# A change to a kernel

A Trainium2 kernel in raw Bass. Each change is traced through the code before it is run; then its result is given, and at the end why.

## The inputs

From the reference program:

~~~python
kernel_name = 'mk_hybrid_d1_jaxref_r4_739cc8'
~~~

The reference program's inputs, by name, type and shape:

~~~text
L0_attn_a_x: float32 [8, 512, 256]
L0_attn_a_attn_W: float32 [256, 512]
L0_attn_a_attn_b: float32 [512]
L0_attn_a_freq_W: float32 [512, 64]
L0_attn_a_freq_b: float32 [64]
L0_attn_a_out_W: float32 [128, 256]
L0_attn_a_out_b: float32 [256]
L0_attn_a_proj_W: float32 [256, 256]
L0_attn_a_proj_b: float32 [256]
L0_attn_a_identity: float32 [256]
L0_attn_b_Wq: float32 [256, 256]
L0_attn_b_Wk: float32 [256, 256]
L0_attn_b_Wv: float32 [256, 256]
L0_attn_b_Wo: float32 [256, 256]
L0_attn_b_gamma: float32 [16]
L0_attn_b_beta: float32 [16]
L0_ffn_Wg: float32 [256, 1024]
L0_ffn_bg: float32 [1024]
L0_ffn_Wu: float32 [256, 1024]
L0_ffn_bu: float32 [1024]
L0_ffn_Wd: float32 [1024, 256]
L0_ffn_bd: float32 [256]
L0_ffn_Wq: float32 [256, 512]
L0_ffn_keys: float32 [4, 64, 2, 64]
L0_ffn_down_embed: float32 [1024, 256]
L0_ffn_up_embed: float32 [1024, 256]
~~~

## The kernel

This version passes the check below. Parts that the changes do not touch are left out, as marked.

~~~python
from contextlib import ExitStack
import math
import concourse.bass as bass
from concourse import mybir
F32 = mybir.dt.float32
F32R = mybir.dt.float32r
BF16 = mybir.dt.bfloat16
U32 = mybir.dt.uint32
ACT = mybir.ActivationFunctionType
ALU = mybir.AluOpType
AX = mybir.AxisListType
P = 128
B, T, C = 8, 512, 256
KC = C // P
TJ = T // P
NF = 64
# ... lines 17 to 20 left out
DCD, NEXP, H, NKEYS, KPH = 1024, 1024, 4, 64, 8
FC = DCD // P
NHI = NEXP // NKEYS
ROWS = 96
HEADS, FEAT = 16, 16
LN_EPS = 1e-5
BIAS = {}
# ... lines 28 to 32 left out
START = 1
class Named:
    pass
class ScanSignals:
    def __init__(self, sem, tag):
        self.all = [sem(f"{tag}_{n}") for n in (
            "stats_ready mv_ready var_eps rstd_ready xn_ready xT_psum xT_ready z_psum v_ready gs_ready "
            "f_psum whole_ready turns_ready wave_ready peak_ready peak_eps scale_ready y_ready y_psum "
            "proj_psum x_added "
        ).split()]
        (self.stats_ready, self.mv_ready, self.var_eps, self.rstd_ready, self.xn_ready, self.xT_psum,
         self.xT_ready, self.z_psum, self.v_ready, self.gs_ready, self.f_psum, self.whole_ready,
         self.turns_ready, self.wave_ready, self.peak_ready, self.peak_eps, self.scale_ready, self.y_ready,
         self.y_psum, self.proj_psum, self.x_added) = self.all
class FfnSignals:
    def __init__(self, sem, tag):
        self.all = [sem(f"{tag}_{n}") for n in (
            "stats_ready mv_ready var_eps rstd_ready xn_ready hT_psum hT_ready sim_psum sim_ready "
            "gu_psum gate_ready mid_ready w_psum reach_ready rank_step below_ready expo_ready "
            "total_ready ln_ready digits_ready turned_psum turned_ready ds_psum E_ready masked pool_sum "
            "mix_ready mix_used over_psum x_added mix_step top_ready hot_ready hot_weighted second_ready rest_ready mid_used over_ready "
        ).split()]
        (self.stats_ready, self.mv_ready, self.var_eps, self.rstd_ready, self.xn_ready, self.hT_psum,
         self.hT_ready, self.sim_psum, self.sim_ready, self.gu_psum, self.gate_ready, self.mid_ready,
         self.w_psum, self.reach_ready, self.rank_step, self.below_ready, self.expo_ready, self.total_ready,
         self.ln_ready, self.digits_ready, self.turned_psum, self.turned_ready, self.ds_psum, self.E_ready,
         self.masked, self.pool_sum, self.mix_ready, self.mix_used, self.over_psum, self.x_added,
         self.mix_step, self.top_ready, self.hot_ready, self.hot_weighted,
         self.second_ready, self.rest_ready, self.mid_used, self.over_ready) = self.all
class AttnSignals:
# ... lines 63 to 73 stand in the diff
def spread(ap, axis, n):
    out = ap.unsqueeze(axis)
    shape = list(out.shape)
    shape[axis] = n
    return out.to_broadcast(shape)
def setup(nc, w, io, sem):
    with ExitStack() as ctx:
        def tmp(name, shape, dt=F32):
            return ctx.enter_context(nc.sbuf_tensor(name, shape, dt))
        bank = [ctx.enter_context(nc.psum_tensor(f"setup_bank{i}", [P, 512], F32)) for i in range(4)]
# ... lines 84 to 105 left out
        loads = [
# ... lines 107 to 126 left out
            (w.gamma[:], io.gamma.partition_broadcast(P)),
            (w.beta[:], io.beta.partition_broadcast(P)),
# ... lines 129 to 133 left out
        for m, src in enumerate((io.b_Wq, io.b_Wk, io.b_Wv, io.b_Wo)):
            loads.append((wrow[:, m], src.rearrange("(r p) c -> p r c", p=P)))
        jobs = []
        def turned(src, dst):
            jobs.append(([(src, None)], P, dst, 1.0))
        for k in range(KC):
            turned(outw[:, k * P:(k + 1) * P], outwT[:, k, :])
            for r in range(KC):
                turned(attnw[:, r, k * P:(k + 1) * P], attnqT[:, k, r * P:(r + 1) * P])
            for h in range(H):
                turned(ffq[:, k, h].rearrange("p q n -> p (q n)"), ffqT[:, h, k * P:(k + 1) * P])
            turned(keys[:, k, :], keysT[:, k, :])
            for e in range(FC):
                turned(de[:, e, k * P:(k + 1) * P], w.deT[:, k, e * P:(e + 1) * P])
            for r in range(2):
                turned(wrow[:, 0, r, k * P:(k + 1) * P], w.wqk[:, k, r * P:(r + 1) * P])
                turned(wrow[:, 1, r, k * P:(k + 1) * P], w.wqk[:, k, C + r * P:C + (r + 1) * P])
                turned(wrow[:, 2, r, k * P:(k + 1) * P], w.wvb[:, k, r * P:(r + 1) * P])
                turned(wrow[:, 3, r, k * P:(k + 1) * P], w.wo[:, k, r * P:(r + 1) * P])
        for half in range(2):
            fw = [freqw[:, 2 * half + k, :] for k in range(KC)]
            cols = slice(half * NF, (half + 1) * NF)
# ... lines 156 to 159 left out
            for name, col in (("gz", bo_col), ("gq", bq_col)):
                at = BIAS[name][0] + half * NF
                jobs.append(([(col[:, k:k + 1], fw[k]) for k in range(KC)], 1, brow[0:1, at:at + NF], 1.0 / TURN))
            if half == 0:
                for d in range(2):
                    at = BIAS["id"][0] + d * NF
                    jobs.append(([(id_col[:, k:k + 1], fw[k]) for k in range(KC)], 1,
                                 brow[0:1, at:at + NF], 1.0 / TURN))
        for q in range(2):
            for h in range(H):
                rows = slice(q * NKEYS, (q + 1) * NKEYS)
                for k in range(KC):
                    jobs.append(([(ffqT[rows, h, k * P:(k + 1) * P],
                                   keysT[rows, h // 2, (h % 2) * NKEYS:(h % 2 + 1) * NKEYS])],
                                 P, w.wsim[:, k, (q * H + h) * NKEYS:(q * H + h + 1) * NKEYS], 1.0))
        with nc.Block() as block:
# ... lines 176 to 188 left out
            def _(pool):
# ... lines 190 to 193 left out
                pool.memset(w.minus_half[:], -0.5)
                pool.memset(w.eps[:], LN_EPS)
# ... lines 196 to 221 left out
            def _(pe):
                pe.wait_ge(loaded, 16 * len(loads))
                pe.wait_ge(ident_ready, 1)
                for n, (products, m, dst, scale) in enumerate(jobs):
# ... lines 226 to 235 left out
                    for k, (lhsT, rhs) in enumerate(products):
# ... lines 237 to 239 left out
            def _(dve):
                for n, (products, m, dst, scale) in enumerate(jobs):
# ... lines 242 to 246 left out
                    else:
                        dve.tensor_scalar(dst, src, scale, None, ALU.mult).then_inc(job_out, 1)
# ... lines 249 to 256 left out
                dve.tensor_scalar(brow[0:1, f0:f0 + NF], fq_row[:], 1.0 / TURN, None, ALU.mult).then_inc(chain, 1)
                dve.tensor_scalar(brow[0:1, f0 + NF:f0 + 2 * NF], fq_row[:], 1.0 / TURN, 0.25,
                                  ALU.mult, ALU.add).then_inc(chain, 1)
# ... lines 260 to 269 left out
def bias(w, name, times=1):
    a, b = BIAS[name]
    return spread(w.bias3[:, a:b], 1, times) if times > 1 else w.bias3[:, a:b]
def scan_attention(nc, w, sem):
    with ExitStack() as ctx:
        def tmp(name, shape, dt=F32):
            return [ctx.enter_context(nc.sbuf_tensor(f"{name}{lane}", shape, dt)) for lane in range(2)]
# ... lines 277 to 284 left out
        whole, turns, wave = tmp("a_whole", [P, T]), tmp("a_turns", [P, T]), tmp("a_wave", [P, T])
        pause = tmp("a_pause", [P, 1])
        peak, scale = tmp("a_peak", [P, TJ]), tmp("a_scale", [P, TJ])
        S = w.scan_signals
# ... lines 289 to 294 left out
        with nc.Block() as block:
            @block.vector
            def _(dve):
                for b in range(B):
                    dve.wait_ge(w.x_loaded[b], 16)
                with dve.Fori(0, ROUNDS) as i:
# ... lines 301 to 308 left out
                    for l in range(2):
                        dve.wait_ge(S.rstd_ready, nth(i, 1, 0, l) + START)
                        for j in range(TJ):
                            dve.tensor_scalar(xn[l][:, j, :], w.x[:, bass.ds(i * 2 * TJ + l * TJ + j, 1), :],
                                              mv[l][:, j, 0:1], rstd[l][:, j:j + 1],
                                              ALU.subtract, ALU.mult).then_inc(S.xn_ready, 1)
# ... lines 315 to 317 left out
                    for s in range(NS):
# ... lines 319 to 322 left out
                        for l in range(2):
# ... lines 324 to 327 left out
                            dve.tensor_scalar(peak[l][:], peak[l][:], 1e-6, None, ALU.add).then_inc(S.peak_eps, 1)
                            dve.wait_ge(S.peak_eps, nth(i, NS, s, l) + START)
                            dve.reciprocal(scale[l][:], peak[l][:]).then_inc(S.scale_ready, 1)
# ... lines 331 to 336 left out
                            else:
                                dve.wait_ge(S.v_ready, nth(i, 1, 0, l) + START)
                                for j in range(TJ):
                                    dve.scalar_tensor_tensor(out=xn[l][:, j, :], in0=zb[l][:, j * C:(j + 1) * C],
                                                             scalar=scale[l][:, j:j + 1], in1=v[l][:, j, :],
                                                             op0=ALU.mult, op1=ALU.mult).then_inc(S.y_ready, 1)
                    for l in range(2):
                        dve.wait_ge(S.proj_psum, nth(i, 1, 0, l) + START)
                        xs = w.x[:, bass.ds((i * 2 + l) * TJ, TJ), :].rearrange("p j c -> p (j c)")
                        dve.tensor_tensor(xs, zb[l][:], xs, ALU.add).then_inc(S.x_added, 1)
            @block.gpsimd
            def _(pool):
                with pool.Fori(0, ROUNDS) as i:
                    for l in range(2):
                        pool.wait_ge(S.mv_ready, i * (2 * TJ) + (l + 1) * TJ + START)
                        pool.wait_ge(S.xn_ready, i * (2 * TJ) + START)
                        pool.tensor_tensor(rstd[l][:], mv[l][:, :, 1], w.eps[:, 0:TJ], ALU.add).then_inc(S.var_eps, 1)
# ... lines 354 to 357 left out
            def _(pe):
# ... lines 359 to 378 left out
                with pe.Fori(0, ROUNDS) as i:
# ... lines 380 to 387 left out
                    for s, n in enumerate(SHIFTS):
                        for l in range(2):
                            pe.wait_ge(S.gs_ready, nth(i, NS, s, l) + START)
                            pe.matmul(fb[l][:], bias(w, "f"), w.ones3b[:], start=True, stop=True)
                            pe.matmul(fb[l][:, 0:n], bias(w, "id"), w.ones3b[:, 0:n], start=False, stop=False,
                                      skip_group_check=True)
# ... lines 394 to 411 left out
                    for l in range(2):
                        pe.wait_ge(S.y_ready, i * (2 * TJ) + (l + 1) * TJ + START)
# ... lines 414 to 419 left out
            def _(act):
                with act.Fori(0, ROUNDS) as i:
# ... lines 422 to 427 left out
                    for s in range(NS):
                        for l in range(2):
                            act.wait_ge(S.f_psum, nth(i, NS, s, l) + START)
                            act.activation(whole[l][:], fb[l][:], ACT.Copy, bias=MAGIC).then_inc(S.whole_ready, 1)
# ... lines 432 to 437 left out
def experts_ffn(nc, w, sem, tag):
    with ExitStack() as ctx:
        def tmp(name, shape, dt=F32):
            return ctx.enter_context(nc.sbuf_tensor(f"{tag}_{name}", shape, dt))
# ... lines 442 to 444 left out
        R = NHI + NKEYS
# ... lines 446 to 469 left out
        scores = tmp("scores", [P, TJ, H, ROWS])
# ... lines 471 to 477 left out
        S = w.ffn_signals[tag]
# ... lines 479 to 481 left out
        with nc.Block() as block:
            @block.vector
            def _(dve):
# ... lines 485 to 493 left out
                def normalise(r):
                    dve.wait_ge(S.rstd_ready, r + 1 + START)
                    for j in range(TJ):
                        dve.tensor_scalar(xn[:, j, :], w.x[:, bass.ds(r * TJ + j, 1), :], mv[:, j, 0:1],
                                          rstd[:, j:j + 1], ALU.subtract, ALU.mult).then_inc(S.xn_ready, 1)
                def a_round(i, last):
# ... lines 500 to 522 left out
                    for t in range(TJ):
# ... lines 524 to 542 left out
                        dve.tensor_tensor(hot_y[t % 2], spread(w.iota_lo[:], 1, H),
                                          spread(idxb[:, 1, of_tile], 2, NKEYS), ALU.is_equal).then_inc(S.hot_ready, 1)
# ... lines 545 to 580 left out
                    dve.tensor_reduce(total[:], row_sum[:], AX.X, ALU.add).then_inc(S.total_ready, 1)
                    link(dve.scalar_tensor_tensor(out=beyond[:], in0=idxb[:, 0], scalar=float(NHI), in1=row_sum[:],
                                                  op0=ALU.is_ge, op1=ALU.mult))
                    with nc.allow_low_precision(reason="whole numbers up to 8, exact in bf16"):
                        dve.tensor_reduce(digits[:].rearrange("p t h r -> p (t h) r")[:, :, 0:NHI], hot_x, AX.X,
                                          ALU.add).then_inc(S.digits_ready, 1)
# ... lines 587 to 606 left out
                    def mix(c):
                        both, last = E[:, c % 2, 0], c == FC - 1
                        dve.wait_ge(S.pool_sum, i * POOL_SUMS + 2 * c + 2 + last + START)
                        dve.tensor_tensor(both, both, E[:, c % 2, 2], ALU.add).then_inc(S.mix_step, 1)
# ... lines 611 to 613 left out
                        dve.tensor_tensor(mixed[c % 2], both, reach[:, c, :], ALU.mult).then_inc(S.mix_ready, 1)
                    dve.wait_ge(S.mid_used, i * FC + FC + START)
                    for c in range(FC):
                        for h in range(H):
                            n = c * H + h
                            dve.wait_ge(S.E_ready, i * (FC * H) + n + 1 + START)
                            dve.scalar_tensor_tensor(out=E[:, c % 2, h], in0=rank_bank[n % 3], scalar=float(KPH),
                                                     in1=E[:, c % 2, h], op0=ALU.is_gt, op1=ALU.mult
                                                     ).then_inc(S.masked, 1)
# ... lines 623 to 632 left out
                    dve.tensor_tensor(xs, acc[:], xs, ALU.add).then_inc(S.x_added, 1)
# ... lines 634 to 639 left out
            def _(pool):
                def deviations(r):
                    pool.wait_ge(S.xn_ready, r * TJ + START)
                    pool.wait_ge(S.mv_ready, r * TJ + TJ + START)
                    pool.tensor_tensor(rstd[:], mv[:, :, 1], w.eps[:, 0:TJ], ALU.add).then_inc(S.var_eps, 1)
                    pool.wait_ge(S.var_eps, r + 1 + START)
                    pool.tensor_tensor(rstd[:], rstd[:], w.minus_half[:, 0:TJ], ALU.pow).then_inc(S.rstd_ready, 1)
                def a_round(i, last):
# ... lines 648 to 655 left out
                    for c in range(FC):
                        for a in (0, 2):
                            pool.wait_ge(S.masked, i * (FC * H) + c * H + a + 2 + START)
# ... lines 659 to 664 left out
                    pool.tensor_tensor(E[:, (FC - 1) % 2, 2], E[:, (FC - 1) % 2, 2], over_row, ALU.add
# ... lines 666 to 671 left out
            def _(pe):
                def turn_x(r):
                    pe.wait_ge(S.xn_ready, r * TJ + TJ + START)
                    pe.wait_ge(S.masked, r * (FC * H) + START)
# ... lines 676 to 689 left out
                def a_round(i, last):
# ... lines 691 to 698 left out
                    for n in range(2):
                        pe.matmul(acc[:, n * 512:(n + 1) * 512], w.ones3[:], bias(w, "bd", 2), start=True, stop=True)
                    def mlp_out(f):
                        pe.wait_ge(S.mid_ready, i * FC + f + 1 + START)
                        for j in range(TJ):
                            mm = pe.matmul(acc[:, j * C:(j + 1) * C], mid[:, f % 4, j * P:(j + 1) * P], w.wd[:, f, :],
                                           start=False, stop=True, skip_group_check=True)
# ... lines 706 to 719 left out
                    def turn_digits(h):
                        if h >= 2:
                            pe.wait_ge(S.rest_ready, i * H + h - 1 + START)
                        for t in range(TJ):
                            pe.transpose(bk[2 + h % 2][0:ROWS, t * P:(t + 1) * P], scores[:, t, h, :], w.ident[:])
# ... lines 725 to 734 left out
                    def experts(c):
                        pe.wait_ge(S.mix_ready, i * FC + c + 1 + START)
                        for j in range(TJ):
                            mm = pe.matmul(acc[:, j * C:(j + 1) * C], mixed[c % 2][:, j * P:(j + 1) * P],
                                           w.ue[:, c, :], start=False, stop=True, skip_group_check=True)
# ... lines 740 to 744 left out
                    for c in range(FC):
                        for h in range(H):
# ... lines 747 to 749 left out
                            if n >= 3:
                                pe.wait_ge(S.masked, i * (FC * H) + n - 2 + START)
# ... lines 752 to 773 left out
            def _(act):
                def evacuate(r):
                    act.wait_ge(S.hT_psum, r + 1 + START)
                    act.activation(hT[:].rearrange("p k t -> p (k t)"), bk01[:], ACT.Copy).then_inc(S.hT_ready, 1)
                    act.activation(idle[:], w.eps[:, 0:1], ACT.Silu)
# ... lines 779 to 781 left out
                def a_round(i, last):
# ... lines 783 to 786 left out
                    def gates(f):
# ... lines 788 to 790 left out
                        act.activation(gate[:, f % 2, :], bk[4] if f % 2 == 0 else bk[0], ACT.Silu,
                                       bias=w.bg[:, f:f + 1]).then_inc(S.gate_ready, 1)
# ... lines 793 to 801 left out
                    for h in range(H):
                        act.wait_ge(S.turned_psum, i * H + h + 1 + START)
                        act.activation(digitsT[:, h, :], bk[4 + h % 2].bitcast(BF16)[0:ROWS, 0:T], ACT.Copy
# ... lines 805 to 823 left out
class Turns:
    def __init__(self, order, readers, before, each, S):
        self.order, self.reader = order, readers
        self.before, self.each = before, each
        self.S = S
# ... lines 829 to 832 left out
    def filled(self, i, name):
        return self.S.filled, i * len(self.each) + len(self.before) + self.order.index(name) + 1 + START
    def read(self, i, name):
        return self._read_to(i, self.order.index(name))
    def _read_to(self, i, at):
        if at >= 0:
            engine = self.reader[self.order[at][0]]
            extra = self._count(self.order[:at + 1], engine)
        else:
            past = self.each if self.each else self.order
            engine = self.reader[past[at][0]]
            extra = -self._count(past[len(past) + at + 1:], engine)
        signal = self.S.act_read if engine == "act" else self.S.dve_read
        return signal, i * self._count(self.each, engine) + self._count(self.before, engine) + extra + START
    def free(self, i, name):
        at = self.order.index(name) - 3
        if at < 0 and not self.before:
            return None
        return self._read_to(i, at)
def linear_attention(nc, w, sem):
    with ExitStack() as ctx:
        def tmp(name, shape, dt=F32):
            return ctx.enter_context(nc.sbuf_tensor(f"b_{name}", shape, dt))
        def psum(name, n):
            return ctx.enter_context(nc.psum_tensor(f"b_{name}", [P, n], F32))
        QH = 4
        GROUPS = HEADS // QH
        UNITS = 3 * GROUPS
        WIDTH = [512, 384, 384]
        BLOCKS = [[(0, 0)], [(1, 0)], [(2, 0), (3, 256)]]
        NG = 2 * HEADS
        HP = HEADS // 2
        VW = 2 * FEAT
        two = [psum(f"two{n}", 1024) for n in range(3)]
        yT, aux = psum("yT", 512), psum("aux", 512)
        stats, mv, rstd = tmp("stats", [P, TJ, 6]), tmp("mv", [P, TJ, 2]), tmp("rstd", [P, TJ])
        pause = tmp("pause", [P, 1])
# ... lines 870 to 876 stand in the diff
        va = tmp("va", [P, TJ, HEADS, VW])
        U = [tmp(f"U{k}", [P, QH, WIDTH[k]]) for k in range(3)]
        y_heads = tmp("y_heads", [P, T])
        den, inv = tmp("den", [P, TJ, QH]), tmp("inv", [P, TJ, QH])
        S = w.attn_signals
        consts = sem("b_consts")
        readers = {"s": "act", "tq": "dve", "tk": "act", "x": "act", "v": "dve", "o": "act", "p": "dve"}
# ... lines 884 to 890 stand in the diff
        final = Turns(s + [("o", 0), ("p", 0)], readers, prepare, each, S)
        def wide(turns, name):
            return two[turns.place(name)]
        with nc.Block() as block:
            @block.vector
            def _(dve):
# ... lines 897 to 902 left out
                        dve.bn_aggr(mv[:, j, :], stats[:, j, :]).then_inc(S.mv_ready, 1)
                def normalise(r):
                    dve.wait_ge(S.rstd_ready, r + 1 + START)
                    for j in range(TJ):
                        dve.tensor_scalar(xn[:, j, :], w.x[:, bass.ds(r * TJ + j, 1), :], mv[:, j, 0:1],
# ... lines 908 to 922 stand in the diff
                    heads, part = qk[:, t, m * HEADS:(m + 1) * HEADS, :], parts[m][:, t % 2]
                    lo = part[:, :, 1:4:2, :] if m else part[:, :, 2:4, :]
                    dve.tensor_tensor(lo, spread(heads, 2, 2), spread(part[:, :, 0, :], 2, 2), ALU.subtract
                                      ).then_inc(S.lo_ready, 1)
                def turned_q(i, turns, t):
                    dve.wait_ge(*turns.filled(i, ("tq", t)))
                    dve.tensor_copy(qkT[0][:, :, t * P:(t + 1) * P],
                                    wide(turns, ("tq", t))[:].rearrange("p (g c) -> p g c", c=P)).then_inc(S.dve_read, 1)
                def values(i, turns):
                    dve.wait_ge(*turns.filled(i, ("v", 0)))
                    dve.tensor_copy(va[:, :, :, 0:FEAT], wide(turns, ("v", 0))[:].rearrange(
                        "p (t h f) -> p t h f", t=TJ, f=FEAT)).then_inc(S.dve_read, 1)
                def take_outputs(i, g):
                    dve.wait_ge(S.y_psum, i * UNITS + 3 * g + 3 + START)
                    dve.tensor_copy(y_heads[:], yT[:]).then_inc(S.y_copied, 1)
                def divide(i, g):
                    dve.wait_ge(S.y_turned, i * GROUPS + g + 1 + START)
                    y = aux[:].rearrange("p (t h f) -> p t h f", t=TJ, f=VW)
                    dve.tensor_scalar(den[:], y[:, :, :, FEAT], 1e-5, None, ALU.add).then_inc(S.den_step, 1)
                    dve.wait_ge(S.den_step, i * (2 * GROUPS) + 2 * g + 1 + START)
                    dve.reciprocal(inv[:], den[:]).then_inc(S.den_step, 1)
                    dve.wait_ge(S.den_step, i * (2 * GROUPS) + 2 * g + 2 + START)
                    out = xn[:].rearrange("p t (h f) -> p t h f", f=FEAT)[:, :, QH * g:QH * (g + 1), :]
                    dve.tensor_tensor(out, y[:, :, :, 0:FEAT], spread(inv[:], 3, FEAT), ALU.mult
                                      ).then_inc(S.y_ready, 1)
                def a_batch(i, turns, last):
                    for u in range(UNITS):
                        g, k = u // 3, u % 3
                        dve.wait_ge(*turns.read(i, ("s", 2 * u + 1)))
                        for _, at in BLOCKS[k]:
                            diagonal = U[k][:, :, at:at + P]
                            mask = dve.tensor_tensor(diagonal, diagonal, spread(w.tri[:], 1, QH), ALU.mult)
                        mask.then_inc(S.masked, 1)
                        if not last:
                            if u == 0:
# ... lines 958 to 967 stand in the diff
                            if g == 1 and not last:
# ... lines 969 to 986 stand in the diff
                        divide(i, GROUPS - 1)
                    dve.wait_ge(*turns.filled(i, ("p", 0)))
                    xs = w.x[:, bass.ds(i * TJ, TJ), :].rearrange("p j c -> p (j c)")
                    dve.tensor_tensor(xs, wide(turns, ("p", 0))[:], xs, ALU.add).then_inc(S.dve_read, 1)
                rows = w.wqk[:].rearrange("p k (g f) -> p k g f", f=FEAT)
                dve.tensor_reduce(mean[:], rows, AX.X, ALU.add).then_inc(consts, 1)
                dve.memset(va[:], 1.0).then_inc(consts, 1)
                dve.wait_ge(consts, 2)
                dve.scalar_tensor_tensor(out=rows, in0=spread(mean[:], 3, FEAT), scalar=-1.0 / FEAT, in1=rows,
                                         op0=ALU.mult, op1=ALU.add).then_inc(consts, 1)
                moments(0)
# ... lines 998 to 1012 stand in the diff
                a_batch(B - 1, final, last=True)
            @block.gpsimd
            def _(pool):
                def deviations(r):
                    pool.wait_ge(S.xn_ready, r * TJ + START)
                    pool.wait_ge(S.mv_ready, r * TJ + TJ + START)
# ... lines 1019 to 1033 stand in the diff
            def _(pe):
                def claim(i, turns, name):
                    free = turns.free(i, name)
                    if free is not None:
                        pe.wait_ge(*free)
                    return wide(turns, name)
                def turn(out):
                    for k in range(KC):
                        for j in range(TJ):
                            mm = pe.transpose(out[:, k * T + j * P:k * T + (j + 1) * P],
                                              xn[:, j, k * P:(k + 1) * P], w.ident[:])
                    mm.then_inc(S.filled, 1)
                def turn_x(i, turns, r):
                    pe.wait_ge(S.xn_ready, r * TJ + TJ + START)
                    turn(claim(i, turns, ("x", 0)))
                def queries_keys(r, t):
                    for k in range(KC):
                        mm = pe.matmul(aux[:], hT[:, k, t * P:(t + 1) * P], w.wqk[:, k, :],
                                       start=(k == 0), stop=(k == KC - 1))
                    mm.then_inc(S.qk_psum, 1)
                def turn_parts(i, turns, r, n):
                    t, m = n // 2, n % 2
                    out = claim(i, turns, turned[n])
                    pe.wait_ge(S.lo_ready, r * (2 * TJ) + n + 1 + START)
                    for hp in range(HP):
                        mm = pe.transpose(out[:, hp * P:(hp + 1) * P],
                                          parts[m][:, t % 2, 2 * hp:2 * hp + 2].rearrange("p h s f -> p (h s f)"), w.ident[:])
                    mm.then_inc(S.filled, 1)
                def values(i, turns):
                    out = claim(i, turns, ("v", 0))
                    for t in range(TJ):
                        for k in range(KC):
# ... lines 1066 to 1087 stand in the diff
                    if k == 0:
                        pe.wait_ge(S.y_copied, i * GROUPS + g + START)
                    for kb, at in BLOCKS[k]:
                        for j in range(QH):
                            mm = pe.matmul(yT[32 * j:32 * j + 32, kb * P:T], va[:, kb, QH * g + j, :],
                                           U[k][:, j, at:at + T - kb * P], start=(kb == 0), stop=True,
                                           skip_group_check=(kb > 0))
                    mm.then_inc(S.y_psum, 1)
                def turn_outputs(i, g):
                    pe.wait_ge(S.y_copied, i * GROUPS + g + 1 + START)
# ... lines 1098 to 1100 left out
                def project(i, turns):
                    out = claim(i, turns, ("o", 0))
                    pe.wait_ge(S.y_ready, i * GROUPS + GROUPS + START)
                    turn(out)
                    out = claim(i, turns, ("p", 0))
                    pe.wait_ge(*turns.read(i, ("o", 0)))
                    for j in range(TJ):
                        for k in range(KC):
                            mm = pe.matmul(out[:, j * C:(j + 1) * C], hT[:, k, j * P:(j + 1) * P], w.wo[:, k, :],
# ... lines 1110 to 1119 stand in the diff
                        if u % 3 == 0 and u > 0:
                            if not last:
                                pe.wait_ge(S.qk_ready, i * TJ + TJ + (1, TJ, TJ)[u // 3 - 1] + START)
                            pe.wait_ge(S.y_ready, i * GROUPS + u // 3 - 1 + START)
                            turn_outputs(i, u // 3 - 1)
                        if 2 <= u < 2 + TJ and not last:
                            if u == 2:
                                pe.wait_ge(*turns.read(i, ("x", 0)))
# ... lines 1128 to 1136 stand in the diff
                        pe.wait_ge(S.y_ready, i * GROUPS + GROUPS - 1 + START)
                        turn_outputs(i, GROUPS - 1)
                    else:
                        values(i, turns)
                    project(i, turns)
                ACT_READS = len([n for n in each if readers[n[0]] == "act"])
                DVE_READS = len(each) - ACT_READS
# ... lines 1144 to 1146 left out
                for t in range(TJ):
                    if t >= 1:
                        pe.wait_ge(S.qk_ready, t + START)
                    queries_keys(0, t)
                for n in range(2 * TJ):
                    turn_parts(0, start, 0, n)
# ... lines 1153 to 1157 left out
            def _(act):
                def to_hT(i, turns, name):
                    act.wait_ge(*turns.filled(i, name))
                    act.activation(hT[:].rearrange("p k t -> p (k t)"), wide(turns, name)[:], ACT.Copy
                                   ).then_inc(S.act_read, 1)
                def take_qk(r, t):
                    act.wait_ge(S.qk_psum, r * TJ + t + 1 + START)
                    act.wait_ge(S.var_ready, r * TJ + max(t - 1, 0) + START)
                    act.activation(squares[:, t % 2].rearrange("p g f -> p (g f)"), aux[:], ACT.Square, scale=0.25
                                   ).then_inc(S.squared, 1)
# ... lines 1168 to 1174 stand in the diff
                    hi = part[:, :, 0:4:2, :] if m else part[:, :, 0:2, :]
                    heads = qk[:, t, m * HEADS:(m + 1) * HEADS, :]
                    act.activation(hi, spread(heads, 2, 2), ACT.Copy).then_inc(S.hi_ready, 1)
                def turned_k(i, turns, t):
                    act.wait_ge(*turns.filled(i, ("tk", t)))
# ... lines 1180 to 1190 stand in the diff
                        g, k = u // 3, u % 3
                        if u >= 3:
                            act.wait_ge(S.y_psum, i * UNITS + u - 2 + START)
                        for q in range(2):
                            act.wait_ge(*turns.filled(i, ("s", 2 * u + q)))
                            act.activation(U[k][:, 2 * q:2 * q + 2, :], wide(turns, ("s", 2 * u + q))[:].rearrange(
                                "p (h c) -> p h c", c=512)[:, :, 0:WIDTH[k]], ACT.Square, scale=0.25
                                ).then_inc(S.act_read, 1)
                        if u == 2 and not last:
# ... lines 1200 to 1212 stand in the diff
def program(nc, io, phases=("a", "f1", "b", "f2")):
    with ExitStack() as ctx:
        def sb(name, shape, dt=F32):
            return ctx.enter_context(nc.sbuf_tensor(name, shape, dt))
        def sem(name):
# ... lines 1218 to 1221 left out
        w.ones3, w.ones3b = sb("ones3", [3, P], BF16), sb("ones3b", [3, T], BF16)
        w.minus_half, w.eps = sb("minus_half", [P, 32]), sb("eps", [P, 32])
# ... lines 1224 to 1231 left out
        w.gamma, w.beta = sb("gamma", [P, FEAT]), sb("beta", [P, FEAT])
# ... lines 1233 to 1258 left out
def arguments(args, out):
    io = Named()
    (io.x, io.attn_W, io.attn_b, io.freq_W, io.freq_b, io.out_W, io.out_b, io.proj_W, io.proj_b,
     io.identity, io.b_Wq, io.b_Wk, io.b_Wv, io.b_Wo, io.gamma, io.beta, io.Wg, io.bg, io.Wu, io.bu,
# ... lines 1263 to 1293 left out
def kernel(**inputs):
# ... lines 1295 to 1303 left out
    out = nc.dram_tensor("out_x", (B, T, C), F32, kind="ExternalOutput").ap()
    program(nc, arguments(args, out))
    return _run(nc, [arrays], core_ids=[0]).results[0]["out_x"]
~~~

## The check

Each version is built for the chip and then run in the instruction-level simulator with its race detector on. The run must end, and the outputs must be finite and agree with the reference within bounds. A version can fail by a data race, a semaphore race, a deadlock, NaN or inf, wrong values, a read of memory that it has not written, or a refusal by the build. The simulator fills memory that was never written with NaN and refuses most reads of bytes that still belong to an earlier tile.

## Change 1, to the kernel above

~~~diff
--- before.py
+++ after.py
@@ -63,11 +63,12 @@
     def __init__(self, sem, tag):
         self.all = [sem(f"{tag}_{n}") for n in (
             "stats_ready mv_ready var_eps rstd_ready xn_ready qk_psum qk_ready squared var_ready "
-            "rms_step rms_ready feat_step hi_ready lo_ready filled act_read dve_read masked "
+            "head_dev rms_step scaled gamma_step feat_ready hi_ready lo_ready filled act_read dve_read masked "
             "y_psum y_copied y_turned den_step y_ready "
         ).split()]
         (self.stats_ready, self.mv_ready, self.var_eps, self.rstd_ready, self.xn_ready, self.qk_psum,
-         self.qk_ready, self.squared, self.var_ready, self.rms_step, self.rms_ready, self.feat_step,
+         self.qk_ready, self.squared, self.var_ready, self.head_dev, self.rms_step, self.scaled,
+         self.gamma_step, self.feat_ready,
          self.hi_ready, self.lo_ready, self.filled, self.act_read, self.dve_read, self.masked,
          self.y_psum, self.y_copied, self.y_turned, self.den_step,
          self.y_ready) = self.all
@@ -870,7 +871,8 @@
         xn = tmp("xn", [P, TJ, C])
         hT = tmp("hT", [P, KC, T])
         qk = tmp("qk", [P, TJ, NG, FEAT])
-        squares, rms = tmp("squares", [P, 2, NG, FEAT]), tmp("rms", [P, TJ, NG])
+        squares = tmp("squares", [P, 2, NG, FEAT])
+        var, rms, step = tmp("var", [P, TJ * NG]), tmp("rms", [P, TJ * NG]), tmp("step", [P, TJ * NG])
         mean = tmp("mean", [P, KC, NG])
         parts = [tmp("q_parts", [P, 2, HEADS, 4, FEAT]), tmp("k_parts", [P, 2, HEADS, 4, FEAT])]
         qkT = [tmp("qT", [P, HP, T], F32R), tmp("kT", [P, HP, T], F32R)]
@@ -884,7 +886,7 @@
         turned = [(("tq", "tk")[m], t) for t in range(TJ) for m in range(2)]
         prepare = [("x", 0)] + turned + [("v", 0)]
         s = [("s", n) for n in range(2 * UNITS)]
-        each = s[0:6] + [("x", 0)] + s[6:] + turned + [("v", 0), ("o", 0), ("p", 0)]
+        each = s[0:7] + [("x", 0)] + s[7:] + turned + [("v", 0), ("o", 0), ("p", 0)]
         assert len(each) % 3 == 0
         start = Turns(prepare, readers, [], [], S)
         steady = Turns(each, readers, prepare, each, S)
@@ -908,15 +910,24 @@
                                           rstd[:, j:j + 1], ALU.subtract, ALU.mult).then_inc(S.xn_ready, 1)
                 def variance(r, t):
                     dve.wait_ge(S.squared, r * TJ + t + 1 + START)
-                    dve.tensor_reduce(rms[:, t, :], squares[:, t % 2], AX.X, ALU.add).then_inc(S.var_ready, 1)
+                    dve.tensor_reduce(var[:, t * NG:(t + 1) * NG], squares[:, t % 2], AX.X, ALU.add
+                                      ).then_inc(S.var_ready, 1)
+                def head_deviations(r):
+                    dve.wait_ge(S.head_dev, r + 1 + START)
+                    dve.reciprocal(rms[:], rms[:]).then_inc(S.rms_step, 1)
+                    dve.tensor_scalar(var[:], var[:], LN_EPS, None, ALU.add).then_inc(S.rms_step, 1)
+                    dve.wait_ge(S.rms_step, r * 5 + 2 + START)
+                    dve.tensor_tensor(step[:], rms[:], rms[:], ALU.mult).then_inc(S.rms_step, 1)
+                    dve.wait_ge(S.rms_step, r * 5 + 3 + START)
+                    dve.scalar_tensor_tensor(out=step[:], in0=step[:], scalar=-0.5, in1=var[:], op0=ALU.mult,
+                                             op1=ALU.mult).then_inc(S.rms_step, 1)
+                    dve.wait_ge(S.rms_step, r * 5 + 4 + START)
+                    dve.scalar_tensor_tensor(out=rms[:], in0=step[:], scalar=1.5, in1=rms[:], op0=ALU.add,
+                                             op1=ALU.mult).then_inc(S.rms_step, 1)
                 def features(r, t):
-                    dve.wait_ge(S.rms_ready, r * TJ + t + 1 + START)
-                    dve.wait_ge(S.qk_ready, r * TJ + t + 1 + START)
-                    for n, (by, op) in enumerate(((spread(rms[:, t], 2, FEAT), ALU.mult), (spread(w.gamma[:], 1, NG), ALU.mult),
-                                                  (spread(w.beta[:], 1, NG), ALU.add))):
-                        if n >= 1:
-                            dve.wait_ge(S.feat_step, (r * TJ + t) * 3 + n + START)
-                        dve.tensor_tensor(qk[:, t], qk[:, t], by, op).then_inc(S.feat_step, 1)
+                    dve.wait_ge(S.rms_step, r * 5 + 5 + START)
+                    dve.tensor_tensor(qk[:, t], qk[:, t], spread(rms[:, t * NG:(t + 1) * NG], 2, FEAT), ALU.mult
+                                      ).then_inc(S.scaled, 1)
                 def lower_part(r, n):
                     t, m = n // 2, n % 2
                     dve.wait_ge(S.hi_ready, r * (2 * TJ) + n + 1 + START)
@@ -958,10 +969,18 @@
                                 moments(i + 1)
                             if u == 1:
                                 normalise(i + 1)
-                            if 4 <= u < 4 + TJ:
-                                variance(i + 1, u - 4)
+                            if 3 <= u < 3 + TJ:
+                                variance(i + 1, u - 3)
+                            if u == 8:
+                                head_deviations(i + 1)
+                                features(i + 1, 0)
+                                features(i + 1, 1)
+                            if u == 9:
+                                features(i + 1, 2)
+                                features(i + 1, 3)
                             if u >= UNITS - 2:
-                                features(i + 1, u - UNITS + 2)
+                                lower_part(i + 1, 2 * (u - UNITS + 2))
+                                lower_part(i + 1, 2 * (u - UNITS + 2) + 1)
                         if k == 0 and g >= 1:
                             take_outputs(i, g - 1)
                         if k == 1 and g >= 1:
@@ -969,18 +988,15 @@
                                 dve.wait_ge(*turns.filled(i, ("x", 0)))
                             divide(i, g - 1)
                     if not last:
-                        lower_part(i + 1, 0)
-                        lower_part(i + 1, 1)
-                        take_outputs(i, GROUPS - 1)
                         for t in range(TJ):
+                            if t >= 2:
+                                lower_part(i + 1, 2 * t)
+                                lower_part(i + 1, 2 * t + 1)
+                            turned_q(i, turns, t)
+                            if t == 0:
+                                take_outputs(i, GROUPS - 1)
                             if t == 1:
                                 divide(i, GROUPS - 1)
-                            if t + 2 < TJ:
-                                features(i + 1, t + 2)
-                            if t + 1 < TJ:
-                                lower_part(i + 1, 2 * t + 2)
-                                lower_part(i + 1, 2 * t + 3)
-                            turned_q(i, turns, t)
                         values(i, turns)
                     else:
                         take_outputs(i, GROUPS - 1)
@@ -998,15 +1014,15 @@
                 normalise(0)
                 for t in range(TJ):
                     variance(0, t)
+                head_deviations(0)
                 for t in range(TJ):
                     features(0, t)
-                lower_part(0, 0)
-                lower_part(0, 1)
                 for t in range(TJ):
-                    if t + 1 < TJ:
-                        lower_part(0, 2 * t + 2)
-                        lower_part(0, 2 * t + 3)
-                    turned_q(0, start, t)
+                    lower_part(0, 2 * t)
+                    lower_part(0, 2 * t + 1)
+                    if t >= 1:
+                        turned_q(0, start, t - 1)
+                turned_q(0, start, TJ - 1)
                 values(0, start)
                 with dve.Fori(0, B - 1) as i:
                     a_batch(i, steady, last=False)
@@ -1019,15 +1035,15 @@
                     pool.tensor_tensor(rstd[:], mv[:, :, 1], w.eps[:, 0:TJ], ALU.add).then_inc(S.var_eps, 1)
                     pool.wait_ge(S.var_eps, r + 1 + START)
                     pool.tensor_tensor(rstd[:], rstd[:], w.minus_half[:, 0:TJ], ALU.pow).then_inc(S.rstd_ready, 1)
-                def head_deviations(r, t):
-                    pool.wait_ge(S.var_ready, r * TJ + t + 1 + START)
-                    pool.tensor_tensor(rms[:, t], rms[:, t], w.eps[:, 0:NG], ALU.add).then_inc(S.rms_step, 1)
-                    pool.wait_ge(S.rms_step, r * TJ + t + 1 + START)
-                    pool.tensor_tensor(rms[:, t], rms[:, t], w.minus_half[:, 0:NG], ALU.pow).then_inc(S.rms_ready, 1)
                 def a_batch(r):
                     deviations(r)
                     for t in range(TJ):
-                        head_deviations(r, t)
+                        pool.wait_ge(S.scaled, r * TJ + t + 1 + START)
+                        pool.tensor_tensor(qk[:, t], qk[:, t], spread(w.gamma[:], 1, NG), ALU.mult
+                                           ).then_inc(S.gamma_step, 1)
+                        pool.wait_ge(S.gamma_step, r * TJ + t + 1 + START)
+                        pool.tensor_tensor(qk[:, t], qk[:, t], spread(w.beta[:], 1, NG), ALU.add
+                                           ).then_inc(S.feat_ready, 1)
                 with pool.Fori(0, B) as r:
                     a_batch(r)
             @block.tensor
@@ -1066,22 +1082,21 @@
                             mm = pe.matmul(out[:, t * C:(t + 1) * C], hT[:, k, t * P:(t + 1) * P], w.wvb[:, k, :],
                                            start=(k == 0), stop=(k == KC - 1))
                     mm.then_inc(S.filled, 1)
-                def scores(i, turns, u):
+                def scores(i, turns, n):
+                    u, q = n // 2, n % 2
                     g, k = u // 3, u % 3
-                    if u == 0:
+                    if n == 0:
                         pe.wait_ge(S.act_read, i * ACT_READS + 1 + TJ + START)
                         pe.wait_ge(S.dve_read, i * DVE_READS + TJ + 1 + START)
-                    for q in range(2):
-                        out = claim(i, turns, ("s", 2 * u + q))
-                        for j in range(2):
-                            h = QH * g + 2 * q + j
-                            rows = slice(64 * (h % 2), 64 * (h % 2) + 64)
-                            for b, (kb, at) in enumerate(BLOCKS[k]):
-                                mm = pe.matmul(out[:, j * 512 + at:j * 512 + at + T - kb * P],
-                                               qkT[1][rows, h // 2, kb * P:(kb + 1) * P],
-                                               qkT[0][rows, h // 2, kb * P:T],
-                                               start=(b == 0), stop=True, skip_group_check=(b > 0))
-                        mm.then_inc(S.filled, 1)
+                    out = claim(i, turns, ("s", n))
+                    for j in range(2):
+                        h = QH * g + 2 * q + j
+                        rows = slice(64 * (h % 2), 64 * (h % 2) + 64)
+                        for b, (kb, at) in enumerate(BLOCKS[k]):
+                            mm = pe.matmul(out[:, j * 512 + at:j * 512 + at + T - kb * P],
+                                           qkT[1][rows, h // 2, kb * P:(kb + 1) * P], qkT[0][rows, h // 2, kb * P:T],
+                                           start=(b == 0), stop=True, skip_group_check=(b > 0))
+                    mm.then_inc(S.filled, 1)
                 def outputs(i, u):
                     g, k = u // 3, u % 3
                     pe.wait_ge(S.masked, i * UNITS + u + 1 + START)
@@ -1110,10 +1125,15 @@
                                            start=(k == 0), stop=(k == KC - 1))
                     mm.then_inc(S.filled, 1)
                 def a_batch(i, turns, last):
-                    scores(i, turns, 0)
+                    for n in range(3):
+                        scores(i, turns, n)
                     for u in range(UNITS):
-                        if u + 1 < UNITS:
-                            scores(i, turns, u + 1)
+                        for n in (2 * u + 3, 2 * u + 4):
+                            if n < 2 * UNITS:
+                                scores(i, turns, n)
+                        if u == UNITS - 1 and not last:
+                            turn_parts(i, turns, i + 1, 0)
+                            turn_parts(i, turns, i + 1, 1)
                         outputs(i, u)
                         if u == 1 and not last:
                             turn_x(i, turns, i + 1)
@@ -1128,9 +1148,9 @@
                             pe.wait_ge(S.qk_ready, i * TJ + TJ + u - 2 + START)
                             pe.wait_ge(S.y_ready, i * GROUPS + (0 if u == 2 else 1) + START)
                             queries_keys(i + 1, u - 2)
-                    for n in range(0 if last else 2 * TJ):
+                    for n in range(0 if last else 2, 0 if last else 2 * TJ):
                         turn_parts(i, turns, i + 1, n)
-                        if n == 1:
+                        if n == 3:
                             pe.wait_ge(S.y_ready, i * GROUPS + GROUPS - 1 + START)
                             turn_outputs(i, GROUPS - 1)
                     if last:
@@ -1168,7 +1188,7 @@
                     act.activation(qk[:, t].rearrange("p g f -> p (g f)"), aux[:], ACT.Copy).then_inc(S.qk_ready, 1)
                 def upper_part(i, turns, r, n):
                     t, m = n // 2, n % 2
-                    act.wait_ge(S.feat_step, (r * TJ + t + 1) * 3 + START)
+                    act.wait_ge(S.feat_ready, r * TJ + t + 1 + START)
                     if n >= 4:
                         act.wait_ge(*turns.filled(i, turned[n - 4]))
                     part = parts[m][:, t % 2].bitcast(F32R)
@@ -1180,11 +1200,16 @@
                     act.activation(qkT[1][:, :, t * P:(t + 1) * P],
                                    wide(turns, ("tk", t))[:].rearrange("p (g c) -> p g c", c=P), ACT.Copy
                                    ).then_inc(S.act_read, 1)
-                def all_parts(i, turns, r):
-                    for n in range(2 * TJ):
-                        upper_part(i, turns, r, n)
-                        if n >= 3 and n % 2 == 1:
-                            turned_k(i, turns, n // 2 - 1)
+                def head_root(r):
+                    act.wait_ge(S.var_ready, r * TJ + TJ + START)
+                    act.activation(rms[:], var[:], ACT.Sqrt, bias=w.eps[:, 0:1]).then_inc(S.head_dev, 1)
+                def later_parts(i, turns, r):
+                    for t in range(TJ):
+                        if t >= 2:
+                            upper_part(i, turns, r, 2 * t)
+                            upper_part(i, turns, r, 2 * t + 1)
+                        if t >= 1:
+                            turned_k(i, turns, t - 1)
                     turned_k(i, turns, TJ - 1)
                 def a_batch(i, turns, last):
                     for u in range(UNITS):
@@ -1200,13 +1225,21 @@
                             to_hT(i, turns, ("x", 0))
                         if 3 <= u < 3 + TJ and not last:
                             take_qk(i + 1, u - 3)
+                        if u == 7 and not last:
+                            head_root(i + 1)
+                        if u >= UNITS - 2 and not last:
+                            upper_part(i, turns, i + 1, 2 * (u - UNITS + 2))
+                            upper_part(i, turns, i + 1, 2 * (u - UNITS + 2) + 1)
                     if not last:
-                        all_parts(i, turns, i + 1)
+                        later_parts(i, turns, i + 1)
                     to_hT(i, turns, ("o", 0))
                 to_hT(0, start, ("x", 0))
                 for t in range(TJ):
                     take_qk(0, t)
-                all_parts(0, start, 0)
+                head_root(0)
+                for n in range(4):
+                    upper_part(0, start, 0, n)
+                later_parts(0, start, 0)
                 with act.Fori(0, B - 1) as i:
                     a_batch(i, steady, last=False)
                 a_batch(B - 1, final, last=True)
~~~

### Trace

1. Hunks in order.
   - Signals: `rms_ready` and `feat_step` go; `head_dev`, `scaled`, `gamma_step` and `feat_ready` come, in the same order in both lists.
   - Buffers: `rms` becomes `[P, TJ*NG]`; `var` and `step` are new.
   - `each`: `("x", 0)` moves from after s5 to after s6.
   - DVE: `variance` writes `var`; `head_deviations` is a new 5-step chain; `features` only scales; gamma and beta move to gpsimd.
   - DVE batch: `variance` moves from u=4..7 to u=3..6; deviations and features go at u=8 and 9, lower parts at u=10 and 11; the tail and start are reordered.
   - PE: `scores` works per half-unit n, three ahead; two `turn_parts` come before `outputs(11)`.
   - ACT: `head_root` at u=7, `upper_part` at u=10 and 11, `later_parts`.

2. Arithmetic of the new chain. ACT writes `rms = sqrt(var + eps)`. DVE forms y = 1/rms, var+eps, y², -0.5·y²·var, then (that + 1.5)·y. This is one Newton step for the inverse root. `rms_step` rises 5 per r and the waits are r*5+2, +3, +4 and +5 (plus START), each on the preceding results. The numbers agree.

3. Does `features` lose its order after the ACT copy into `qk` now that `qk_ready` is gone? `head_root` is issued on ACT after all four `take_qk` calls (u=7 after u=3..6). ScalarE is strict FIFO, as the Trainium skill's PSUM page states, and DVE waits `head_dev` before the chain. That wait closes it.

4. Gpsimd on `qk`: it waits `scaled` at r*TJ+t+1, multiplies by gamma, waits `gamma_step`, adds beta and increments `feat_ready`. ACT waits `feat_ready`, and DVE `lower_part` waits `hi_ready`, which follows. All operands are fp32 SBUF, legal there. `w.gamma` and `w.beta` are loaded in `setup`.

5. Slot order on PE. GROUPS=4, UNITS=12, 24 score halves; `each` has 24+1+8+3 = 36 entries. PE issues s0,s1,s2; at u=0 s3,s4; at u=1 s5,s6, `outputs(1)`, then `turn_x`; at u=2 s7,s8. So PE fills s0..s6, x, s7, s8, which matches the new `each` with x at index 7. The tail tq0,tk0,...,v,o,p matches too.

6. Read order on ACT. In `a_batch`, unit u reads s(2u) and s(2u+1), each with `then_inc(S.act_read, 1)`. The branch `if u == 2 and not last:` followed by `to_hT(i, turns, ("x", 0))` is unchanged. ACT therefore reads s0..s5, x, s6, s7. Its x is the 7th act read of the batch and s6 the 8th.

7. Does that mismatch matter? `_read_to` uses `extra = self._count(self.order[:at + 1], engine)`, so it assumes readers follow the list. For s6 (index 6) the count is 7; for x (index 7) it is 8. s8 has index 9, and `free` takes `at = 9 - 3 = 6`, which is s6. So `claim` for s8 waits for act_read to be 7 above the batch base, which ACT's x read already satisfies. s6 has not necessarily been read then. (The body of `_count` is left out; its use as an engine count follows from these calls.)

8. Does another line order ACT's read of s6 before PE's write of s8?
   - s7 has index 8, so it waits for s5 (6 reads).
   - Between `turn_x` and s8 on PE there is only s7's claim; `outputs(1)` is earlier and waits `masked` for unit 1.
   - The `turns.read(i, ("x", 0))` wait, which needs 8 reads, is issued after `scores` and `outputs(2)` at u=2.
   - ACT's s6 read waits only `y_psum` (i*12+1) and `filled` for s6, both earlier work.

   Nothing orders the two. Places recur every three entries, as the `- 3` and the assert `len(each) % 3 == 0` show, so s6 and s8 share one `two` tensor. PE writes it while ACT reads the same PSUM banks. The Trainium skill's PSUM page says that such simultaneous access is not arbitrated and is an error. This is a PE-write against ACT-read race in batch 0 at u=2.

9. Other moved waits: DVE `variance` at u=4 now handles t=1 and waits the second `squared`. That comes from ACT `take_qk(i+1, 1)`, which waits `qk_psum`, from PE `queries_keys(i+1, 1)` at PE u=3. PE there waits `S.y_ready, i * GROUPS + (0 if u == 2 else 1) + START`, so it needs `divide(i, 0)`. DVE issues `divide(i, 0)` at u=4 in the `k == 1` branch, after the variance. Previously u=4 handled t=0, whose projection needs no new `y_ready`. Can `y_ready` rise otherwise? Only `divide` increments it. So DVE waits for ACT, ACT for PE, and PE for DVE: a hang as well.

10. Which is met first? The hang needs PE at u=3 and DVE at u=4. The s8 overwrite is at PE u=2, before both. PE reaches s8 since its claim needs just x's read, and x needs only normalise at DVE u=1. ACT's s6 read is issued right after x, just as PE is released. DVE at u=3 waits s7's read and t=0's variance, both reachable. The conflict therefore occurs on the way to the hang.

11. Startup: `head_root(0)` follows four `take_qk`; upper parts 0..3, then `later_parts`. PE's third transpose onward claims tq0 and tk0, read by DVE after lower parts 2,3 and by ACT at t=1. No cycle appears there, so the first batch is reached.

12. Weighing. Two faults stand: an unordered PSUM overwrite of s6 by s8, whose accesses are unordered on every schedule, and a certain wait cycle a unit later. The race is reached first in simulated time, so a data race is the forecast; a detector reporting only at the end could show the hang instead.

Verdict before the run: it fails with a data race (chance of passing: 2 in 100).

### Result

The version failed with a data race.

~~~text
PsumBankConflict: PSUM bank conflict (core 0): PE WRITE(b_two1) and the earlier Activation READ(b_two1) both use PSUM bank 2, partitions 0-31, and nothing orders them: the earlier instruction is Activation instruction #718 and engine PE is only synchronized with Activation instructions through #717.
Prior Instruction I-5421 : ACT Activation wait:S[b_filled]>=R[Activation_tmp_5418] out=[dt.float32@b_U0_set:[[2048, 128], [1, 1024]]] in=[dt.float32@b_two1_set:[[1024, 128], [1, 1024]], 0, 0.25, 0] func=ActivationFunctionType.Square  update:S[b_act_read]++1
Current Instruction I-4723 :  PE Matmult wait:S[b_act_read]>=R[PE_tmp_4720] out=[dt.float32@b_two1_set:[[1024, 128], [1, 384]]] in=[dt.float32r@b_qT_set+1152:[[4096, 64], [1, 384]], dt.float32r@b_kT_set+1152:[[4096, 64], [1, 128]]] start_tensor_calc=True stop_tensor_calc=True tile_size=(64, 128) tile_position=(0, 0) 
~~~

## Trying a fix

Steps 6 to 8 found it: Activation #718, writing `b_U0`, is s6's read; #717 is x's; PE's 384-column write into `b_two1` is s8. ACT must read x between s6 and s7. Step 9's certain hang also needs `variance` issued after `divide`.

~~~diff
--- before.py
+++ after.py
@@ -970,6 +970,4 @@
                             if u == 1:
                                 normalise(i + 1)
-                            if 3 <= u < 3 + TJ:
-                                variance(i + 1, u - 3)
                             if u == 8:
                                 head_deviations(i + 1)
@@ -988,4 +986,6 @@
                                 dve.wait_ge(*turns.filled(i, ("x", 0)))
                             divide(i, g - 1)
+                        if 3 <= u < 3 + TJ and not last:
+                            variance(i + 1, u - 3)
                     if not last:
                         for t in range(TJ):
@@ -1222,6 +1222,6 @@
                                 "p (h c) -> p h c", c=512)[:, :, 0:WIDTH[k]], ACT.Square, scale=0.25
                                 ).then_inc(S.act_read, 1)
-                        if u == 2 and not last:
-                            to_hT(i, turns, ("x", 0))
+                            if u == 3 and q == 0 and not last:
+                                to_hT(i, turns, ("x", 0))
                         if 3 <= u < 3 + TJ and not last:
                             take_qk(i + 1, u - 3)
~~~

ACT now reads s0 to s6, x, s7, as `each` lists, so s8's seventh read is s6 and PE's eighth is x. At u=4 `divide(i, 0)` releases the second projection before DVE waits for its squares. At u=3 and u=6 `take_outputs` needs only outputs issued before the awaited projection. The last variance still precedes `head_root`. The reordered tail and start trace without a cycle; a hidden buffer race remains the main risk. Chance of passing: 88 in 100.

The patched version passed the check.

The run confirms that the two moves together pass the check; the patched version was not run on a chip. The patch cures the fault: s6's read is now the one that s8's claim counts. No run tested the `variance` move alone, so the hang rests on the printed waits. Given up: ACT's x read waits behind s6, and at u=3 and u=6 `variance` now follows `take_outputs`, though only u=4 needed the move.

## Why change 1 failed

A wait on a count of reads frees a slot only if, in the order in which the engine really reads, the slot's own read is among those counted, or something else orders that read before the write. The rule comes from `_read_to`, with the body of `_count` left out. Before the change the list had x after s5, and ACT read it there under `if u == 2 and not last:`.

The second rule is that an engine must not wait for work that needs its own later instruction. Before the change, `variance` at u=4 took t=0, whose projection needs no `divide` of the batch. The change made it t=1, which does.

The fault is real on a chip: by the Trainium skill's PSUM page, a TensorE write and a ScalarE read of one bank and quadrant at once are not arbitrated, and the read mostly returns wrong data.

The trace in hindsight. The forecast of a data race was right. Steps 6 to 8 decided it.

Step 10, "x needs only normalise at DVE u=1", is false: x at index 7 also claims `at` = 4, so ACT must have read s4.

Step 11, "third transpose onward claims tq0 and tk0", is false: the third, tq1 at index 3, claims x; the fourth claims tq0 and the fifth tk0.

Step 7 rested partly on the left-out `_count`; the message supports its reading. The hang of step 9 follows from the printed waits but was not run to. The patched version lacks it: `divide(i, g - 1)` stands before `variance(i + 1, u - 3)`.

To carry over. When a change moves an entry in a list from which slot waits are counted, list each reader engine's actual order of reads beside it and check that the slot's own read is among those the wait counts, or is ordered before the write in another way. An unchanged reader can satisfy the count with a different read.
